# A change to a kernel

A Trainium2 kernel in Tile for eight cores. Each change is traced through the code before it is run; then its result is given, and at the end why.

## The inputs

From the reference program:

~~~python
kernel_name = 'mk_sandwich_d2_jaxref_r8_bbb123'
~~~

The reference program's inputs, by name, type and shape, before any split over the cores:

~~~text
L0_attn_x: bfloat16 [8, 512, 128]
L0_attn_wq: bfloat16 [128, 128]
L0_attn_bq: bfloat16 [128]
L0_attn_wk: bfloat16 [128, 128]
L0_attn_bk: bfloat16 [128]
L0_attn_wv: bfloat16 [128, 128]
L0_attn_bv: bfloat16 [128]
L0_attn_wo: bfloat16 [128, 128]
L0_attn_bo: bfloat16 [128]
L0_ffn_W_fc: bfloat16 [512, 128]
L0_ffn_ln_w: bfloat16 [512]
L0_ffn_ln_b: bfloat16 [512]
L0_ffn_W_proj: bfloat16 [128, 512]
L1_attn_Wq: bfloat16 [16, 128, 64]
L1_attn_Wk: bfloat16 [16, 128, 64]
L1_attn_Wv: bfloat16 [16, 128, 64]
L1_attn_Wo: bfloat16 [1024, 128]
L1_attn_gamma: bfloat16 [128]
L1_attn_beta: bfloat16 [128]
L1_ffn_Wq: bfloat16 [128, 128]
L1_ffn_bq: bfloat16 [128]
L1_ffn_Wk: bfloat16 [128, 128]
L1_ffn_bk: bfloat16 [128]
L1_ffn_Wv: bfloat16 [128, 128]
L1_ffn_bv: bfloat16 [128]
L1_ffn_Wo: bfloat16 [128, 128]
L1_ffn_bo: bfloat16 [128]
L1_ffn_router_w: bfloat16 [128, 1]
L1_ffn_router_b: bfloat16 [1]
L1_ffn_W1: bfloat16 [4, 128, 512]
L1_ffn_b1: bfloat16 [4, 512]
L1_ffn_W2: bfloat16 [4, 512, 128]
L1_ffn_b2: bfloat16 [4, 128]
L1_ffn_ln1_g: bfloat16 [128]
L1_ffn_ln1_b: bfloat16 [128]
L1_ffn_ln2_g: bfloat16 [128]
L1_ffn_ln2_b: bfloat16 [128]
~~~

## The kernel

This version passes the check below.

~~~python
from concourse import mybir
import concourse.bass as bass
dt = mybir.dt
A = mybir.AluOpType
F = mybir.ActivationFunctionType
ET = mybir.EngineType
X = mybir.AxisListType.X
BF = dt.bfloat16
FP = dt.float32
NT = 4
SC8 = 8.0 ** -0.5
SC64 = 0.125
Z_HI = 1e30
Z_LO = 1e-30
LAT = {"A": 80, "V": 130, "P": 110, "E": 210}
WARM = 8000.0
TICK = 3413.0
DUTY = 0.5
TABLE = 1283
def input_shard_spec():
    return {"L0_attn_x": (("core_a", "core_b", "hbm"), None, None)}
def V(d, n=False):
    return ("op", "V", d, n, None)
def PL(d, n=False):
    return ("op", "P", d, n, None)
def PE(d, n=False, w=1.0):
    return ("op", "E", d, n, w)
def AC(d, n=False, tab=None):
    return ("op", "A", d, n, tab)
class Task:
    def __init__(self, gen, prio):
        self.gen, self.prio, self.t, self.all = gen, prio, 0.0, 0.0
        self.req = None
class Order:
    def __init__(self, banks, slots, limits, filler):
        self.filler = filler
        self.pe = []
        self.slots = [[0.0, t] for t in slots]
        self.halves = [[[0.0, b[:, 0:512]], [0.0, b[:, 512:1024]]] for b in banks]
        self.full = banks
        self.lim = limits
        self.used = {k: 0 for k in limits}
        self.held = {}
        self.free = {"A": 0.0, "V": 0.0, "P": 0.0, "E": 0.0}
        self.ev = {}
        self.tab = "E"
        self.tasks = []
        self.now = 0.0
        self.log = []
    def add(self, gen, prio):
        t = Task(gen, prio)
        self.tasks.append(t)
        self.resume(t, None)
    def resume(self, t, val):
        try:
            t.req = t.gen.send(val)
        except StopIteration:
            t.req = None
            self.tasks.remove(t)
    def take(self, kind, now):
        busy = {id(h) for hs in self.held.values() for h in hs}
        if kind == "S":
            for i in sorted(range(len(self.full)), key=lambda i: max(h[0] for h in self.halves[i])):
                hs = self.halves[i]
                if not any(id(h) in busy for h in hs):
                    b = self.full[i]
                    self.held[id(b)] = hs
                    return max(h[0] for h in hs), b
            return None
        fr = [(id(hs[1 - k]) not in busy, max(h[0], now), i, k) for i, hs in enumerate(self.halves)
              for k, h in enumerate(hs) if id(h) not in busy]
        if not fr:
            return None
        _, ft, i, k = min(fr)
        h = self.halves[i][k]
        self.held[id(h[1])] = [h]
        return ft, h[1]
    def settle(self, force):
        moved = True
        while moved:
            moved = False
            for t in sorted(self.tasks, key=lambda t: t.prio):
                r = t.req
                while r is not None and t in self.tasks:
                    k = r[0]
                    if k == "wait":
                        if not all(n in self.ev for n in r[1]):
                            break
                        t.t = max([t.t] + [self.ev[n] for n in r[1]])
                        self.resume(t, None)
                    elif k == "slot":
                        if not self.slots or (t.t > self.now + 1500 and not force):
                            break
                        self.slots.sort(key=lambda b: b[0])
                        ft, b = self.slots.pop(0)
                        t.t = max(t.t, ft)
                        self.resume(t, b)
                    elif k == "unslot":
                        self.slots.append([t.t, r[1]])
                        self.resume(t, None)
                    elif k == "set":
                        self.ev[r[1]] = t.t
                        self.resume(t, None)
                    elif k == "sync":
                        t.t = max(t.t, t.all)
                        self.resume(t, None)
                    elif k == "bank":
                        if self.used[r[1]] >= self.lim[r[1]] or (t.t > self.now + 200 and not force):
                            break
                        got = self.take(r[1], t.t)
                        if got is None:
                            break
                        self.used[r[1]] += 1
                        t.t = max(t.t, got[0])
                        self.resume(t, got[1])
                    elif k == "free":
                        self.used[r[1]] -= 1
                        for h in self.held.pop(id(r[2])):
                            h[0] = t.t
                        self.resume(t, None)
                    else:
                        break
                    moved = True
                    r = t.req
    def keep_warm(self, t0):
        if "zer" not in self.ev or t0 < self.ev["zer"] or self.free["E"] > t0 - 40:
            return False
        self.pe = [p for p in self.pe if p[0] > t0 - TICK]
        if sum(p[1] for p in self.pe) > (DUTY if t0 > WARM else 1.0) * TICK:
            return False
        busy = {id(h) for hs in self.held.values() for h in hs}
        fr = [h for hs in self.halves for h in hs if id(h) not in busy and h[0] < t0 - 300]
        if not fr:
            return False
        h = min(fr, key=lambda h: h[0])
        d = 215 if t0 > WARM else 427
        self.filler(h[1])
        self.free["E"] = t0 + d
        self.pe.append((t0, d))
        self.log.append((t0, d, "E", 99))
        return True
    def run(self):
        while self.tasks:
            self.settle(False)
            cands = {}
            for t in self.tasks:
                r = t.req
                if r[0] == "op":
                    cands.setdefault(r[1], []).append((t, r[2], r[4]))
                elif r[0] == "any":
                    e = min(r[1], key=lambda e: max(self.free[e], t.t) + r[1][e])
                    cands.setdefault(e, []).append((t, r[1][e], None))
            if not cands:
                self.settle(True)
                if not any(t.req[0] in ("op", "any") for t in self.tasks):
                    if self.tasks:
                        raise RuntimeError("stuck: " + str([(t.prio, t.req) for t in self.tasks]))
                continue
            best = None
            for e, cs in cands.items():
                t0 = max(self.free[e], min(c[0].t for c in cs))
                if best is None or t0 < best[0]:
                    best = (t0, e)
            t0, e = best
            if self.keep_warm(t0):
                continue
            c = min((c for c in cands[e] if c[0].t <= t0), key=lambda c: (c[0].prio, c[0].t))
            t, dur, tab = c
            start = t0
            if e == "E":
                dur *= 0.55 if start > WARM else 1.0
                self.pe.append((start, dur * tab))
            elif tab is not None and tab != self.tab:
                start += TABLE
                self.tab = tab
            fin = start + dur
            self.free[e] = fin
            self.log.append((start, dur, e, t.prio))
            self.now = t0
            nodep = t.req[0] == "op" and t.req[3]
            t.all = max(t.all, fin + LAT[e])
            t.t = max(t.t, start) if nodep else max(t.t, fin + LAT[e])
            self.resume(t, e)
class Net:
    def __init__(self, tc, ins, pools, banks):
        self.tc = tc
        self.nc = tc.nc
        self.ins = ins
        self.c, self.w, self.s, self.bp, self.pt = pools
        self.banks = banks
        self.k = 0
    def load(self):
        nc, c, ins = self.nc, self.c, self.ins
        W = self.W = {}
        xr = ins["L0_attn_x"].rearrange("b (t p) d -> p (b t) d", p=128)
        self.xin = [c.tile([128, 128], BF, name=f"xin{t}") for t in range(NT)]
        def ld(key, shape, src, eng=None):
            tl = c.tile(shape, BF, name="w_" + key)
            (eng or nc.sync).dma_start(out=tl[:], in_=src)
            W[key] = tl
        def col(key, name, eng=None):
            ld(key, [128, 1], ins[name].rearrange("(p o) -> p o", o=1), eng)
        def bc(key, name, n):
            src = ins[name]
            if len(src.shape) == 2:
                src = src.rearrange("a b -> (a b)")
            ld(key, [128, n], src.rearrange("(o n) -> o n", o=1).broadcast_to([128, n]))
        nc.sync.dma_start(out=self.xin[0][:], in_=xr[:, 0, :])
        nc.scalar.dma_start(out=self.xin[1][:], in_=xr[:, 1, :])
        ld("wk", [128, 128], ins["L0_attn_wk"][:, :])
        ld("wq", [128, 128], ins["L0_attn_wq"][:, :], nc.scalar)
        col("bk", "L0_attn_bk")
        col("bq", "L0_attn_bq", nc.scalar)
        nc.sync.dma_start(out=self.xin[2][:], in_=xr[:, 2, :])
        ld("wv", [128, 128], ins["L0_attn_wv"][:, :], nc.scalar)
        bc("bv", "L0_attn_bv", 128)
        nc.scalar.dma_start(out=self.xin[3][:], in_=xr[:, 3, :])
        ld("wfc", [128, 4, 128], ins["L0_ffn_W_fc"].rearrange("(c p) d -> p c d", p=128))
        ld("wo", [128, 128], ins["L0_attn_wo"][:, :])
        ld("wpj", [128, 4, 128], ins["L0_ffn_W_proj"].rearrange("o (c p) -> o c p", p=128))
        self.bz = c.tile([128, 2816], BF, name="bz")
        ro = 0
        self.brow, self.bsrc = {}, []
        for key, name, n in (("bo", "L0_attn_bo", 128), ("b2o", "L1_ffn_bo", 128), ("b2", "L1_ffn_b2", 512), ("b1", "L1_ffn_b1", 2048)):
            src = ins[name]
            if len(src.shape) == 2:
                src = src.rearrange("a b -> (a b)")
            self.bsrc.append((ro, n, src.rearrange("(o n) -> o n", o=1)))
            self.brow[key] = self.bz[:, ro:ro + n]
            ro += n
        self.ld, self.col, self.bc = ld, col, bc
    def load_late(self):
        nc, ins = self.nc, self.ins
        ld, col, bc = self.ld, self.col, self.bc
        ld("lnw", [128, 4], ins["L0_ffn_ln_w"].rearrange("(c p) -> p c", p=128))
        ld("lnb", [128, 4], ins["L0_ffn_ln_b"].rearrange("(c p) -> p c", p=128))
        for k in "qkv":
            ld("w1" + k, [128, 16, 64], ins["L1_attn_W" + k].rearrange("h d e -> d h e"))
        ld("w1o", [128, 8, 128], ins["L1_attn_Wo"].rearrange("(c p) d -> p c d", p=128))
        bc("gam", "L1_attn_gamma", 128)
        bc("bet", "L1_attn_beta", 128)
        for k in "qkvo":
            ld("w2" + k, [128, 128], ins["L1_ffn_W" + k][:, :])
        col("b2q", "L1_ffn_bq")
        col("b2k", "L1_ffn_bk")
        bc("b2v", "L1_ffn_bv", 128)
        bc("rw", "L1_ffn_router_w", 128)
        bc("rb", "L1_ffn_router_b", 1)
        for k in ("ln1_g", "ln1_b", "ln2_g", "ln2_b"):
            bc(k, "L1_ffn_" + k, 128)
        ld("W1", [128, 4, 512], ins["L1_ffn_W1"].rearrange("e d f -> d e f"))
        ld("W2", [128, 16, 128], ins["L1_ffn_W2"].rearrange("e (c p) d -> p (e c) d", p=128))
    def rows(self):
        for ro, n, src in self.bsrc:
            self.nc.sync.dma_start(out=self.bz[0:1, ro:ro + n], in_=src)
    def alloc_consts(self):
        c = self.c
        self.sts = [c.tile([128, 9], FP, name=f"st{i}") for i in range(20)]
        self.sti = [0, 0]
        self.nhalf = c.tile([128, 1], FP, name="nhalf")
        self.idf = c.tile([128, 128], FP, name="idf")
        self.idb = c.tile([128, 128], BF, name="idb")
        self.hm = c.tile([128, 4, 128], BF, name="hm")
        self.ones = c.tile([128, 128], BF, name="ones")
        self.onef = c.tile([128, 128], FP, name="onef")
        self.zer = c.tile([128, 512], BF, name="zer")
        self.e0 = c.tile([128, 128], BF, name="e0")
        self.io4 = c.tile([128, 4], FP, name="io4")
        self.rz = c.tile([128, 192], FP, name="rz")
        self.rbf = c.tile([128, 1], FP, name="rbf")
        self.warm = c.tile([128, 1], FP, name="warm")
        self.av = [c.tile([128, 16, 9], BF, name=f"ava{t}") for t in range(NT)]
        self.bv = [c.tile([128, 16, 65], BF, name=f"bva{t}") for t in range(NT)]
        self.cv = [c.tile([128, 16, 9], BF, name=f"cva{t}") for t in range(NT)]
    def consts_v(self):
        nc = self.nc
        yield V(60)
        nc.vector.memset(self.nhalf[:], -0.5)
        yield ("set", "nh")
        for i in range(4):
            yield from self.st_init(i)
        yield ("set", "st")
        yield V(200, True)
        nc.vector.memset(self.ones[:], 1.0)
        yield V(300, True)
        nc.vector.memset(self.zer[:], 0.0)
        yield ("set", "zer")
        for t in range(NT):
            yield V(60, True)
            nc.vector.memset(self.av[t][:, :, 8:9], 1.0)
        yield ("set", "av")
        yield ("wait", ["h1"])
        yield V(100)
        h4 = self.c.tile([128, 4], FP, name="h4")
        nc.vector.tensor_reduce(out=h4[:], in_=self.h1[:].rearrange("p (g m) -> p m g", m=4), axis=X, op=A.add)
        yield AC(520)
        nc.scalar.activation(out=self.hm[:], in_=h4[:].unsqueeze(2).broadcast_to([128, 4, 128]), func=F.Copy)
        yield ("set", "hm")
        for i in range(4, 20):
            yield from self.st_init(i)
        yield ("set", "st2")
    def st_init(self, i):
        nc, st = self.nc, self.sts[i]
        yield V(60, True)
        nc.vector.memset(st[:, 6:8], 0.0)
        yield V(60, True)
        nc.vector.memset(st[:, 8:9], 128 * (1e-3 if i >= 16 else 1e-5))
    def table(self):
        yield ("wait", ["nh"])
        yield AC(1500)
        self.nc.scalar.activation(out=self.warm[:], in_=self.nhalf[:], func=F.Exp)
    def consts_p(self):
        nc, c = self.nc, self.c
        yield PL(200)
        nc.gpsimd.memset(self.idf[:], 1.0)
        yield PL(200)
        nc.gpsimd.affine_select(out=self.idf[:], in_=self.idf[:], pattern=[[1, 128]], compare_op=A.is_equal,
                                fill=0.0, base=0, channel_multiplier=-1)
        yield PL(180)
        nc.gpsimd.tensor_copy(out=self.idb[:], in_=self.idf[:])
        yield ("set", "id")
        h1 = self.h1 = c.tile([128, 16], FP, name="h1")
        yield PL(60)
        nc.gpsimd.memset(h1[:], 1.0)
        yield PL(100)
        nc.gpsimd.affine_select(out=h1[:], in_=h1[:], pattern=[[-8, 16]], compare_op=A.is_ge,
                                fill=0.0, base=0, channel_multiplier=1)
        yield PL(100)
        nc.gpsimd.affine_select(out=h1[:], in_=h1[:], pattern=[[8, 16]], compare_op=A.is_ge,
                                fill=0.0, base=7, channel_multiplier=-1)
        yield ("set", "h1")
        yield PL(200)
        nc.gpsimd.memset(self.e0[:], 0.0)
        yield PL(100)
        nc.gpsimd.memset(self.e0[0:1, :], 1.0)
        for h in range(2):
            yield PL(750)
            nc.gpsimd.memset(self.bz[:, h * 1408:h * 1408 + 1408].bitcast(FP), 0.0)
        self.rows()
        self.load_late()
        yield ("set", "late")
        yield PL(200)
        nc.gpsimd.memset(self.onef[:], 1.0)
        for e in range(4):
            yield PL(60)
            nc.gpsimd.memset(self.io4[:, e:e + 1], float(e))
        for t in range(NT):
            yield PL(80)
            nc.gpsimd.memset(self.bv[t][:, :, 64:65], 1.0)
            yield PL(80)
            nc.gpsimd.memset(self.cv[t][:, :, 8:9], 1.0)
        yield ("wait", ["c0"])
        yield PL(124)
        nc.gpsimd.tensor_copy(out=self.rbf[:], in_=self.W["rb"][:])
    def ffn_weights(self):
        nc, c, W = self.nc, self.c, self.W
        self.q = {}
        yield ("wait", ["id", "fw", "late"])
        for key in ("wfc", "wpj"):
            if key == "wpj":
                yield ("wait", ["a3"])
            w = W[key]
            rs = c.tile([128, 1], FP, name="rs" + key)
            ab = self.bp.tile([128, 512], BF, name="ab")
            wf = w[:].rearrange("p a b -> p (a b)")
            yield AC(480)
            nc.scalar.activation(out=ab[:], in_=wf, func=F.Abs, accum_out=rs[:])
            ps = yield ("bank", "M")
            yield PE(50)
            nc.tensor.matmul(out=ps[:, 0:1], lhsT=self.onef[:], rhs=rs[:], start=True, stop=True)
            th = c.tile([128, 2], FP, name="th" + key)
            yield V(70)
            nc.vector.tensor_scalar(out=th[:, 0:1], in0=ps[:, 0:1], scalar1=0.5 / 65536, scalar2=0.5e-6, op0=A.mult, op1=A.add)
            yield ("free", "M", ps)
            yield V(70)
            nc.vector.tensor_scalar(out=th[:, 1:2], in0=th[:, 0:1], scalar1=-1.0, scalar2=None, op0=A.mult)
            ng = self.bp.tile([128, 512], BF, name="ng")
            yield V(263)
            nc.vector.tensor_scalar(out=ng[:], in0=wf, scalar1=th[:, 1:2], scalar2=None, op0=A.is_lt)
            tq = c.tile([128, 4, 128], BF, name="tq" + key)
            yield V(600)
            nc.vector.scalar_tensor_tensor(out=tq[:].rearrange("p a b -> p (a b)"), in0=wf,
                                           scalar=th[:, 0:1], in1=ng[:], op0=A.is_gt, op1=A.subtract)
            bk = yield ("bank", "M")
            pb = bk.bitcast(BF)
            yield PE(400)
            for k in range(4):
                nc.tensor.transpose(out=pb[:, k * 128:(k + 1) * 128], in_=tq[:, k, :], identity=self.idb[:])
            tt = c.tile([128, 4, 128], BF, name="tt" + key)
            yield from self.copy(tt[:].rearrange("p a b -> p (a b)"), pb[:, 0:512], 512, True)
            yield ("free", "M", bk)
            self.q[key] = tt
            yield ("set", key)
        lwf = c.tile([128, 4], FP, name="lwf")
        yield V(70)
        nc.vector.tensor_copy(out=lwf[:], in_=W["lnw"][:])
        wps = c.tile([128, 4, 129], BF, name="wps")
        yield PL(60)
        nc.gpsimd.memset(wps[:, :, 128:129], 1.0)
        lbb = c.tile([128, 4, 128], BF, name="lbb")
        for k in range(4):
            yield V(130)
            nc.vector.tensor_scalar(out=wps[:, k, 0:128], in0=self.q["wpj"][:, k, :], scalar1=lwf[:, k:k + 1], scalar2=None, op0=A.mult)
            yield V(130)
            nc.vector.tensor_scalar(out=lbb[:, k, :], in0=self.ones[:], scalar1=W["lnb"][:, k:k + 1], scalar2=None, op0=A.mult)
        self.wps = wps
        ub = c.tile([128, 2, 128], FP, name="ub")
        ps = yield ("bank", "M")
        yield PE(900)
        for k in range(4):
            nc.tensor.matmul(out=ps[:, 0:128], lhsT=self.ones[:], rhs=wps[:, k, 0:128], start=(k == 0), stop=(k == 3))
        for k in range(4):
            nc.tensor.matmul(out=ps[:, 128:256], lhsT=lbb[:, k, :], rhs=self.q["wpj"][:, k, :], start=(k == 0), stop=(k == 3),
                             skip_group_check=True)
        yield from self.copy(ub[:].rearrange("p a b -> p (a b)"), ps[:, 0:256], 256)
        yield ("free", "M", ps)
        self.u, self.bb = ub[:, 0, :], ub[:, 1, :]
        yield ("set", "ffw")
    def copy(self, out, src, n, bf=False):
        e = yield ("any", {"V": 65 + n * (0.52 if bf else 1.04), "A": 52 + n / 1.2})
        if e == "V":
            self.nc.vector.tensor_copy(out=out, in_=src)
        else:
            self.nc.scalar.activation(out=out, in_=src, func=F.Copy)
    def stats(self, src, eps):
        nc, s = self.nc, self.s
        if eps == 1e-3:
            st = self.sts[16 + self.sti[1] % 4]
            self.sti[1] += 1
        else:
            st = self.sts[self.sti[0] % 16]
            self.sti[0] += 1
        yield V(202)
        nc.vector.bn_stats(out=st[:, 0:6], in_=src)
        mv = s.tile([128, 2], FP, name="mv")
        yield V(78)
        nc.vector.bn_aggr(out=mv[:], in_=st[:])
        r = yield from self.rstd(mv[:, 1:2])
        return mv[:, 0:1], r
    def rstd(self, var):
        r = self.s.tile([128, 1], FP, name="r")
        yield PL(505)
        self.nc.gpsimd.tensor_tensor(out=r[:], in0=var, in1=self.nhalf[:], op=A.pow)
        return r[:, 0:1]
    def norm(self, out, src, m, r):
        yield V(256)
        self.nc.vector.tensor_scalar(out=out, in0=src, scalar1=m, scalar2=r, op0=A.subtract, op1=A.mult)
    def resid_ln(self, x, src, name):
        nc, s = self.nc, self.s
        t0, n0 = x
        m, r = yield from self.stats(src, 1e-5)
        no = self.w.tile([128, 1], FP, name=name + "n")
        yield PL(70, True)
        nc.gpsimd.tensor_tensor(out=no[:], in0=m, in1=r, op=A.mult)
        if n0 is not None:
            yield PL(70, True)
            nc.gpsimd.tensor_tensor(out=no[:], in0=no[:], in1=n0, op=A.add)
        to = self.w.tile([128, 128], FP, name=name)
        yield V(263)
        nc.vector.scalar_tensor_tensor(out=to[:], in0=src, scalar=r, in1=t0, op0=A.mult, op1=A.add)
        return to[:], no[:, 0:1]
    def transpose_b(self, src_bf, name):
        nc = self.nc
        bk = yield ("bank", "M")
        pb = bk.bitcast(BF)
        yield PE(107)
        nc.tensor.transpose(out=pb[:, 0:128], in_=src_bf, identity=self.idb[:])
        o = self.w.tile([128, 128], BF, name=name)
        yield from self.copy(o[:], pb[:, 0:128], 128, True)
        yield ("free", "M", bk)
        return o
    def transpose_f(self, src, name):
        nc = self.nc
        bk = yield ("bank", "M")
        yield PE(213)
        nc.tensor.transpose(out=bk[:, 0:128], in_=src, identity=self.idf[:])
        o = self.w.tile([128, 128], BF, name=name)
        yield from self.copy(o[:], bk[:, 0:128], 128)
        yield ("free", "M", bk)
        return o
    def qkv8(self, xT, pre, t):
        nc, W = self.nc, self.W
        p = "w" if pre == "a" else "w2"
        b = "b" if pre == "a" else "b2"
        va = (self.av if pre == "a" else self.cv)[t]
        ps = yield ("bank", "M")
        yield PE(321)
        nc.tensor.matmul(out=ps[:, 0:128], lhsT=W[p + "q"][:], rhs=xT[:], start=True, stop=True)
        nc.tensor.matmul(out=ps[:, 128:256], lhsT=W[p + "k"][:], rhs=xT[:], start=True, stop=True)
        nc.tensor.matmul(out=ps[:, 256:384], lhsT=xT[:], rhs=W[p + "v"][:], start=True, stop=True)
        kT = self.w.tile([128, 128], BF, name=f"{pre}kT{t}")
        yield V(230, True)
        nc.vector.tensor_scalar(out=kT[:], in0=ps[:, 128:256], scalar1=W[b + "k"][:, 0:1], scalar2=None, op0=A.add)
        qm = self.w.tile([128, 4, 128], BF, name=f"{pre}qm{t}")
        yield V(640, True)
        nc.vector.scalar_tensor_tensor(out=qm[:], in0=ps[:, 0:128].unsqueeze(1).broadcast_to([128, 4, 128]),
                                       scalar=W[b + "q"][:, 0:1], in1=self.hm[:], op0=A.add, op1=A.mult)
        yield ("sync",)
        yield V(200)
        nc.vector.tensor_tensor(out=va[:, :, 0:8], in0=ps[:, 256:384].rearrange("p (h e) -> p h e", e=8),
                                in1=W[b + "v"][:].rearrange("p (h e) -> p h e", e=8), op=A.add)
        yield ("free", "M", ps)
        return qm, kT, va
    def opened(self, key):
        nc = self.nc
        if key not in self.ost:
            self.ost[key] = True
            n = self.on[key]
            o = yield ("bank", "O")
            yield PE(30 + n * 0.6)
            nc.tensor.matmul(out=o[:, 0:n], lhsT=self.zer[:, 0:128], rhs=self.zer[:, 0:n], start=True, stop=False, skip_group_check=True)
            self.o[key] = o
            yield ("set", f"open{key}")
        else:
            yield ("wait", [f"open{key}"])
        return self.o[key]
    def unit8(self, ok, off, q, k, r, diag, waits, done):
        nc = self.nc
        yield ("wait", waits)
        pt = yield ("slot",)
        sp = yield ("bank", "S")
        qm, kT, va = self.qkv[q][0], self.qkv[k][1], self.qkv[k][2]
        yield PE(450, w=0.5)
        for i in range(2):
            r0 = 32 * (2 * r + i)
            nc.tensor.matmul(out=sp[:, i * 512:i * 512 + 512], lhsT=kT[r0:r0 + 32, :],
                             rhs=qm[r0:r0 + 32, :, :].rearrange("p a b -> p (a b)"), start=True, stop=True)
        yield AC(904, False, "E")
        nc.scalar.activation(out=pt[:].rearrange("p a b -> p (a b)"), in_=sp[:], func=F.Exp, scale=SC8)
        yield ("free", "S", sp)
        if diag:
            yield PL(1060)
            nc.gpsimd.affine_select(out=pt[:], in_=pt[:], pattern=[[0, 8], [1, 128]], compare_op=A.is_ge,
                                    fill=0.0, base=0, channel_multiplier=-1)
        o = yield from self.opened(ok)
        yield PE(300, w=0.25)
        for i in range(8):
            h = r * 8 + i
            nc.tensor.matmul(out=o[:, off + h * 9:off + h * 9 + 9], lhsT=pt[:, i, :], rhs=va[:, h, :], start=False,
                             stop=False, skip_group_check=True)
        yield ("unslot", pt)
        yield ("set", done)
    def finish8(self, o, off, rzo):
        nc = self.nc
        ov = o[:, off:off + 144].rearrange("p (h e) -> p h e", e=9)
        rz = self.rz[:, rzo:rzo + 16]
        yield V(165)
        nc.vector.reciprocal(out=rz.unsqueeze(2), in_=ov[:, :, 8:9])
        at = self.s.tile([128, 128], BF, name="at")
        yield V(202)
        nc.vector.tensor_tensor(out=at[:].rearrange("p (h e) -> p h e", e=8), in0=ov[:, :, 0:8],
                                in1=rz.unsqueeze(2).broadcast_to([128, 16, 8]), op=A.mult)
        return at
    def project8(self, at, wo, bias, res):
        nc = self.nc
        ps = yield ("bank", "M")
        pb = ps.bitcast(BF)
        yield PE(107)
        nc.tensor.transpose(out=pb[:, 512:640], in_=at[:], identity=self.idb[:])
        aT = self.w.tile([128, 128], BF, name="aT" + str(self.nk()))
        yield from self.copy(aT[:], pb[:, 512:640], 128, True)
        yield PE(214 if res is None else 641)
        nc.tensor.matmul(out=ps[:, 0:128], lhsT=self.e0[:], rhs=bias, start=True, stop=False)
        if res is not None:
            nc.tensor.matmul(out=ps[:, 0:128], lhsT=self.idf[:], rhs=res, start=False, stop=False)
        nc.tensor.matmul(out=ps[:, 0:128], lhsT=aT[:], rhs=wo[:], start=False, stop=True)
        return ps
    def nk(self):
        self.k = (self.k + 1) % 4
        return self.k
    def l0_pre(self, t):
        yield ("wait", ["st", f"x{t}"])
        xin = self.xin[t]
        m, r = yield from self.stats(xin[:], 1e-5)
        xn = self.s.tile([128, 128], BF, name="xnb")
        yield from self.norm(xn[:], xin[:], m, r)
        yield ("wait", ["id"])
        xT = yield from self.transpose_b(xn[:], f"xTa{t}")
        yield ("wait", ["hm", "av"])
        self.qkv[("a", t)] = yield from self.qkv8(xT, "a", t)
        yield ("set", f"a{t}")
    def l0_post(self, t):
        nc = self.nc
        yield ("wait", [f"A{t}.{j}.{r}" for j in range(t + 1) for r in range(2)])
        o, off = self.o[("a", t // 3)], 144 * (t % 3)
        yield ("wait", ["st2"])
        at = yield from self.finish8(o, off, t * 16)
        yield ("set", f"fa{t}")
        if t >= 2:
            yield ("wait", [f"fa{k}" for k in range(3 * (t // 3), t + 1)])
            yield ("free", "O", o)
        ps = yield from self.project8(at, self.W["wo"], self.brow["bo"], None)
        self.x1[t] = yield from self.resid_ln((self.xin[t][:], None), ps[:, 0:128], f"x1_{t}")
        yield ("free", "M", ps)
        x1 = self.x1[t][0]
        m, r = yield from self.stats(x1, 1e-5)
        xn = self.s.tile([128, 128], BF, name="xnb")
        yield from self.norm(xn[:], x1, m, r)
        fT = yield from self.transpose_b(xn[:], f"fT{t}")
        yield ("wait", ["wfc"])
        ps = yield ("bank", "M")
        yield PE(428)
        for k in range(4):
            nc.tensor.matmul(out=ps[:, k * 128:(k + 1) * 128], lhsT=self.q["wfc"][:, k, :], rhs=fT[:], start=True, stop=True)
        self.gp[t] = ps
        yield ("set", f"gp{t}")
    def l0_gelu(self, ts):
        nc = self.nc
        yield ("wait", [f"gp{t}" for t in ts])
        for t in ts:
            g = self.w.tile([128, 4, 128], BF, name=f"g{t}")
            yield AC(478, True, "G")
            nc.scalar.activation(out=g[:].rearrange("p a b -> p (a b)"), in_=self.gp[t], func=F.Gelu)
            self.g[t] = g
        yield ("sync",)
        for t in ts:
            yield ("free", "M", self.gp[t])
            yield ("set", f"g{t}")
    def l0_ffn(self, t):
        nc, s = self.nc, self.s
        yield ("wait", [f"g{t}", "ffw"])
        g = self.g[t]
        ps = yield ("bank", "M")
        yield PE(430, True)
        for k in range(4):
            nc.tensor.matmul(out=ps[:, 0:129], lhsT=g[:, k, :], rhs=self.wps[:, k, :], start=(k == 0), stop=(k == 3))
        g2 = self.bp.tile([128, 4, 128], BF, name="g2")
        yield V(330)
        nc.vector.tensor_tensor(out=g2[:], in0=g[:], in1=g[:], op=A.mult)
        nm = s.tile([128, 1], FP, name="nm")
        yield V(70, True)
        nc.vector.tensor_scalar(out=nm[:], in0=ps[:, 128:129], scalar1=-1.0 / 512, scalar2=None, op0=A.mult)
        yield PE(110)
        for k in range(4):
            nc.tensor.matmul(out=ps[:, 129:130], lhsT=g2[:, k, :], rhs=self.ones[:, 0:1], start=False, stop=(k == 3), skip_group_check=True)
        e2 = s.tile([128, 1], FP, name="e2")
        yield V(70)
        nc.vector.tensor_scalar(out=e2[:], in0=ps[:, 129:130], scalar1=1.0 / 512, scalar2=1e-5, op0=A.mult, op1=A.add)
        var = s.tile([128, 1], FP, name="var")
        yield V(70)
        nc.vector.scalar_tensor_tensor(out=var[:], in0=nm[:], scalar=nm[:, 0:1], in1=e2[:], op0=A.mult, op1=A.subtract, reverse1=True)
        t1 = s.tile([128, 128], FP, name="t1")
        yield V(263, True)
        nc.vector.scalar_tensor_tensor(out=t1[:], in0=self.u, scalar=nm[:, 0:1], in1=ps[:, 0:128], op0=A.mult, op1=A.add)
        r = yield from self.rstd(var[:])
        yield ("sync",)
        yield ("free", "M", ps)
        y = s.tile([128, 128], FP, name="y")
        yield V(263)
        nc.vector.scalar_tensor_tensor(out=y[:], in0=t1[:], scalar=r, in1=self.bb, op0=A.mult, op1=A.add)
        self.x2[t] = yield from self.resid_ln(self.x1[t], y[:], f"x2_{t}")
        W = self.W
        m, r = yield from self.stats(self.x2[t][0], 1e-5)
        xn = self.w.tile([128, 128], FP, name=f"xn3_{t}")
        yield from self.norm(xn[:], self.x2[t][0], m, r)
        self.xn3[t] = xn
        xT = yield from self.transpose_f(xn[:], f"xT3{t}")
        res = []
        for k in "qk":
            o = self.w.tile([128, 8, 128], BF, name=f"b{k}T{t}")
            res.append(o)
        va = self.bv[t]
        self.b[t] = (res[0], res[1], va)
        for hf in range(2):
            for i in range(2):
                yield from self.proj64("qk"[i], hf, xT, res[i])
            yield ("sync",)
            yield ("set", f"b{t}.{hf}")
        wv = W["w1v"][:].rearrange("p h e -> p (h e)")
        for hf in range(2):
            ps = yield ("bank", "M")
            yield PE(428)
            nc.tensor.matmul(out=ps, lhsT=xT[:], rhs=wv[:, hf * 512:(hf + 1) * 512], start=True, stop=True)
            yield from self.copy(va[:, hf * 8:hf * 8 + 8, 0:64], ps.rearrange("p (h e) -> p h e", e=64), 512)
            yield ("free", "M", ps)
            yield ("set", f"bv{t}.{hf}")
    def proj64(self, k, hf, xT, o):
        nc = self.nc
        wv = self.W["w1" + k][:].rearrange("p h e -> p (h e)")
        ps = yield ("bank", "M")
        yield PE(428)
        for i in range(4):
            cc = hf * 4 + i
            nc.tensor.matmul(out=ps[:, i * 128:(i + 1) * 128], lhsT=wv[:, cc * 128:(cc + 1) * 128], rhs=xT[:], start=True, stop=True)
        yield from self.copy(o[:, hf * 4:hf * 4 + 4, :].rearrange("p a b -> p (a b)"), ps, 512)
        yield ("free", "M", ps)
    def unit64(self, t, entries, name, waits):
        nc = self.nc
        yield ("wait", waits)
        slot = yield ("slot",)
        sp = yield ("bank", "S")
        qT = self.b[t][0]
        n = len(entries)
        yield PE(107 * n)
        for i, (j, cc) in enumerate(entries):
            for sd in range(2):
                nc.tensor.matmul(out=sp[:, sd * 512 + i * 128:sd * 512 + (i + 1) * 128], lhsT=self.b[j][1][64 * sd:64 * sd + 64, cc, :],
                                 rhs=qT[64 * sd:64 * sd + 64, cc, :], start=True, stop=True)
        pt = slot[:].rearrange("p (a b) c -> p a b c", a=2)
        yield AC(52 + n * 213, False, "E")
        nc.scalar.activation(out=pt[:, :, 0:n, :].rearrange("p a b c -> p a (b c)"),
                             in_=sp[:].rearrange("p (a b) -> p a b", a=2)[:, :, 0:n * 128], func=F.Exp, scale=SC64)
        yield ("free", "S", sp)
        d = [i for i, (j, cc) in enumerate(entries) if j == t]
        if d:
            a, b = d[0], d[-1] + 1
            assert d == list(range(a, b))
            yield PL(60 + 256 * (b - a))
            nc.gpsimd.affine_select(out=pt[:, :, a:b, :], in_=pt[:, :, a:b, :], pattern=[[0, 2], [0, b - a], [1, 128]],
                                    compare_op=A.is_ge, fill=0.0, base=0, channel_multiplier=-1)
        hqs = sorted({cc // 2 for j, cc in entries})
        yield ("wait", [f"bv{j}.{cc // 4}" for j, cc in entries])
        os = {}
        for hq in hqs:
            os[hq] = yield from self.opened(("b", t, hq))
        yield PE(108 * n + 60)
        for i, (j, cc) in enumerate(entries):
            o = os[cc // 2]
            for sd in range(2):
                hl = (cc % 2) * 2 + sd
                nc.tensor.matmul(out=o[:, hl * 65:hl * 65 + 65], lhsT=pt[:, sd, i, :], rhs=self.b[j][2][:, cc * 2 + sd, :],
                                 start=False, stop=False, skip_group_check=True)
        yield ("unslot", slot)
        yield ("set", name)
    def plan64(self, t):
        out = []
        for P in range(2):
            ccs = range(P * 4, P * 4 + 4)
            if t == 0:
                us = [[(0, cc) for cc in ccs]]
            elif t == 2:
                us = [[(j, cc) for j in (0, 1) for cc in ccs[0:2]], [(j, cc) for j in (0, 1) for cc in ccs[2:4]], [(2, cc) for cc in ccs]]
            else:
                us = [[(j, cc) for j in (j0, j0 + 1) for cc in ccs[h:h + 2]] for h in (0, 2) for j0 in range(0, t + 1, 2)]
            out.append(us)
        return out
    def l1_tasks(self, sch, t, prio):
        done = [[], [], [], []]
        for hq in range(4):
            self.on[("b", t, hq)] = 260
        for P, us in enumerate(self.plan64(t)):
            for ui, ent in enumerate(us):
                nm = f"B{t}.{P}.{ui}"
                for hq in {cc // 2 for j, cc in ent}:
                    done[hq].append(nm)
                sch.add(self.unit64(t, ent, nm, [f"b{j}.{P}" for j in {j for j, cc in ent} | {t}]), prio)
        self.at1[t] = self.w.tile([128, 16, 64], BF, name=f"at1_{t}")
        for hq in range(4):
            sch.add(self.l1_norm(t, hq, done[hq]), prio - 1)
        sch.add(self.l1_post(t), 3 + t)
    def l1_norm(self, t, hq, waits):
        nc = self.nc
        yield ("wait", waits)
        o = self.o[("b", t, hq)]
        at = self.at1[t]
        ov = o[:, 0:260].rearrange("p (h e) -> p h e", e=65)
        rzo = 64 + t * 16 + hq * 4
        rz = self.rz[:, rzo:rzo + 4]
        yield V(100)
        nc.vector.reciprocal(out=rz.unsqueeze(2), in_=ov[:, :, 64:65])
        yield V(335)
        nc.vector.tensor_tensor(out=at[:, hq * 4:hq * 4 + 4, :], in0=ov[:, :, 0:64],
                                in1=rz.unsqueeze(2).broadcast_to([128, 4, 64]), op=A.mult)
        yield ("free", "O", o)
        yield ("set", f"N{t}.{hq}")
    def l1_post(self, t):
        nc, s, W = self.nc, self.s, self.W
        av = self.at1[t][:].rearrange("p h e -> p (h e)")
        ps = aT = None
        for hf in range(2):
            yield ("wait", [f"N{t}.{2 * hf}", f"N{t}.{2 * hf + 1}"])
            bk = yield ("bank", "M")
            pb = bk.bitcast(BF)
            yield PE(428)
            for k in range(4):
                nc.tensor.transpose(out=pb[:, k * 128:(k + 1) * 128], in_=av[:, (hf * 4 + k) * 128:(hf * 4 + k + 1) * 128], identity=self.idb[:])
            aT = self.w.tile([128, 512], BF, name=f"aT1_{t}_{hf}")
            yield from self.copy(aT[:], pb[:, 0:512], 512, True)
            yield ("free", "M", bk)
            if hf == 0:
                ps = yield ("bank", "M")
                yield PE(427)
                nc.tensor.matmul(out=ps[:, 0:128], lhsT=self.idf[:], rhs=self.xn3[t][:], start=True, stop=False)
            yield PE(428)
            for k in range(4):
                nc.tensor.matmul(out=ps[:, 0:128], lhsT=aT[:, k * 128:(k + 1) * 128], rhs=W["w1o"][:, hf * 4 + k, :], start=False, stop=(hf == 1 and k == 3))
        y = ps[:, 0:128]
        m, r = yield from self.stats(y, 1e-3)
        z = yield from self.affine(y, m, r, W["gam"][:], W["bet"][:], "z")
        yield ("free", "M", ps)
        self.x3[t] = yield from self.resid_ln(self.x2[t], z[:], f"x3_{t}")
        m, r = yield from self.stats(self.x3[t][0], 1e-5)
        xn = self.w.tile([128, 128], FP, name=f"xn4_{t}")
        yield from self.norm(xn[:], self.x3[t][0], m, r)
        u3 = self.w.tile([128, 128], FP, name=f"u3_{t}")
        yield PL(430, True)
        nc.gpsimd.tensor_scalar(out=u3[:], in0=self.x3[t][0], scalar1=self.x3[t][1], scalar2=None, op0=A.subtract)
        self.u3[t] = u3
        self.xn4[t] = xn
        xT = yield from self.transpose_f(xn[:], f"xT4{t}")
        self.qkv[("c", t)] = yield from self.qkv8(xT, "c", t)
        yield ("set", f"c{t}")
    def affine(self, y, m, r, g, b, name):
        nc, s = self.nc, self.s
        t1 = s.tile([128, 128], FP, name="t1")
        yield V(263)
        nc.vector.scalar_tensor_tensor(out=t1[:], in0=y, scalar=m, in1=g, op0=A.subtract, op1=A.mult)
        z = s.tile([128, 128], FP, name=name)
        yield V(263)
        nc.vector.scalar_tensor_tensor(out=z[:], in0=t1[:], scalar=r, in1=b, op0=A.mult, op1=A.add)
        return z
    def l2_post(self, t, res):
        nc, s, W = self.nc, self.s, self.W
        yield ("wait", [f"C{t}.{j}.{r}" for j in range(4) for r in range(2)])
        o, off = self.o[("c", t // 3)], 144 * (t % 3)
        at = yield from self.finish8(o, off, 128 + t * 16)
        ps = yield from self.project8(at, W["w2o"], self.brow["b2o"], self.xn4[t][:])
        y = ps[:, 0:128]
        m, r = yield from self.stats(y, 1e-5)
        xp = yield from self.affine(y, m, r, W["ln1_g"][:], W["ln1_b"][:], "xp")
        yield ("free", "M", ps)
        xT = yield from self.transpose_f(xp[:], f"xT5{t}")
        self.xT5[t] = xT
        self.xp[t] = xp
        yield ("set", f"xp{t}")
        h = self.w.tile([128, 16, 128], BF, name=f"h{t}")
        for hf in range(2):
            sp = yield ("bank", "S")
            yield PE(1712)
            for i in range(8):
                ec = hf * 8 + i
                e, cc = divmod(ec, 4)
                nc.tensor.matmul(out=sp[:, i * 128:(i + 1) * 128], lhsT=self.brow["b1"][:, ec * 128:(ec + 1) * 128], rhs=self.e0[:], start=True, stop=False)
                nc.tensor.matmul(out=sp[:, i * 128:(i + 1) * 128], lhsT=W["W1"][:, e, cc * 128:(cc + 1) * 128], rhs=xT[:], start=False, stop=True)
            hv = h[:, hf * 8:hf * 8 + 8, :].rearrange("p a b -> p (a b)")
            en = yield ("any", {"V": 1131, "A": 904})
            if en == "A":
                nc.scalar.activation(out=hv, in_=sp[:], func=F.Relu)
            else:
                nc.vector.tensor_scalar(out=hv, in0=sp[:], scalar1=0.0, scalar2=None, op0=A.max)
            yield ("free", "S", sp)
        ps = yield ("bank", "M")
        yield PE(2140)
        nc.tensor.matmul(out=ps, lhsT=self.e0[:], rhs=self.brow["b2"], start=True, stop=False, skip_group_check=True)
        for ec in range(16):
            e = ec // 4
            nc.tensor.matmul(out=ps[:, e * 128:(e + 1) * 128], lhsT=h[:, ec, :], rhs=W["W2"][:, ec, :], start=False, stop=(ec % 4 == 3), skip_group_check=True)
        yield ("wait", [f"oh{t}"])
        oh = self.oh[t]
        acc = xp
        for e in range(4):
            nx = s.tile([128, 128], FP, name="acc")
            yield V(263)
            nc.vector.scalar_tensor_tensor(out=nx[:], in0=ps[:, e * 128:(e + 1) * 128], scalar=oh[:, e:e + 1], in1=acc[:], op0=A.mult, op1=A.add)
            acc = nx
        yield ("free", "M", ps)
        m, r = yield from self.stats(acc[:], 1e-5)
        z = yield from self.affine(acc[:], m, r, W["ln2_g"][:], W["ln2_b"][:], "z")
        m, r = yield from self.stats(z[:], 1e-5)
        n = s.tile([128, 128], FP, name="n")
        yield from self.norm(n[:], z[:], m, r)
        yield V(202)
        nc.vector.tensor_tensor(out=res[:, t, :], in0=n[:], in1=self.u3[t][:], op=A.add)
    def router(self, t):
        nc, s, W = self.nc, self.s, self.W
        yield ("wait", [f"xp{t}"])
        xp = self.xp[t]
        kt = s.tile([128, 128], FP, name="kt")
        key = s.tile([128, 1], FP, name="key")
        yield V(280)
        nc.vector.tensor_tensor_reduce(out=kt[:], in0=xp[:], in1=W["rw"][:], op0=A.mult, op1=A.add, scale=1.0,
                                       scalar=self.rbf[:, 0:1], accum_out=key[:])
        ki = s.tile([128, 1], dt.int32, name="ki")
        yield V(69)
        nc.vector.tensor_copy(out=ki[:], in_=key[:])
        gt = s.tile([128, 1], FP, name="gt")
        yield V(69)
        nc.vector.tensor_tensor(out=gt[:], in0=ki[:], in1=key[:], op=A.is_gt)
        fl = s.tile([128, 1], dt.int32, name="fl")
        yield V(69)
        nc.vector.tensor_tensor(out=fl[:], in0=ki[:], in1=gt[:], op=A.subtract)
        yield V(69)
        nc.vector.tensor_scalar(out=fl[:], in0=fl[:], scalar1=3, scalar2=None, op0=A.bitwise_and)
        ef = s.tile([128, 1], FP, name="ef")
        yield V(69)
        nc.vector.tensor_copy(out=ef[:], in_=fl[:])
        oh = s.tile([128, 4], FP, name="oh")
        yield V(131)
        nc.vector.tensor_scalar(out=oh[:], in0=self.io4[:], scalar1=ef[:, 0:1], scalar2=None, op0=A.is_equal)
        self.oh[t] = oh
        yield ("set", f"oh{t}")
    def filler(self, bank):
        self.nc.tensor.matmul(out=bank, lhsT=self.zer[:, 0:128], rhs=self.zer[:], start=True, stop=True)
    def fresh(self):
        for k in ("gp", "x1", "g", "x2", "xn3", "b", "x3", "u3", "xn4", "xT5", "xp", "oh", "at1"):
            setattr(self, k, [None] * NT)
        self.qkv, self.o, self.ost, self.on = {}, {}, {}, {}
    def run(self, res):
        self.fresh()
        self.alloc_consts()
        nc = self.nc
        sch = Order(self.banks, self.pt, {"S": 2, "O": 3, "M": 4}, self.filler)
        self.sch = sch
        for t in range(NT):
            sch.ev[f"x{t}"] = 2200.0 + 150 * t
        sch.ev["fw"] = 7000.0
        sch.add(self.consts_v(), 0)
        sch.add(self.consts_p(), 0)
        sch.add(self.table(), 0)
        for t in range(NT):
            sch.add(self.l0_pre(t), 1 + t)
        sch.add(self.ffn_weights(), 8)
        for t in range(NT):
            for j in range(t + 1):
                for r in range(2):
                    sch.add(self.unit8(("a", t // 3), 144 * (t % 3), ("a", t), ("a", j), r, j == t, [f"a{t}", f"a{j}"], f"A{t}.{j}.{r}"), 10 + t)
            sch.add(self.l0_post(t), 3 + t)
        sch.add(self.l0_gelu((0, 1)), 0)
        sch.add(self.l0_gelu((2, 3)), 0)
        for t in range(NT):
            sch.add(self.l0_ffn(t), 3 + t)
            self.l1_tasks(sch, t, 20 + 2 * t)
        for k in "ac":
            self.on[(k, 0)], self.on[(k, 1)] = 432, 144
        for t in range(NT):
            for j in range(NT):
                for r in range(2):
                    pr = 30 + max(t, j) if max(t, j) < 3 else (34 + t if t < 3 else 38)
                    sch.add(self.unit8(("c", t // 3), 144 * (t % 3), ("c", t), ("c", j), r, False, [f"c{t}", f"c{j}"], f"C{t}.{j}.{r}"), pr)
            sch.add(self.l2_post(t, res), 9 + t)
            sch.add(self.router(t), 9.5 + t)
        sch.run()
        print('PRED', max(sch.free.values()))
def kernel(tc, ins, outs):
    nc = tc.nc
    out = outs[0]
    with (
        tc.sbuf_pool(name="c", bufs=1) as c,
        tc.sbuf_pool(name="w", bufs=1) as w,
        tc.sbuf_pool(name="s", bufs=8) as s,
        tc.sbuf_pool(name="bp", bufs=2) as bp,
        tc.psum_pool(name="pp", bufs=1) as pp,
    ):
        banks = [pp.tile([128, 1024], FP, name=f"bank{i}") for i in range(4)]
        pt = [c.tile([128, 8, 128], BF, name=f"pt{i}") for i in range(10)]
        net = Net(tc, ins, (c, w, s, bp, pt), banks)
        res = c.tile([128, NT, 128], BF, name="res")
        net.load()
        with tc.manual_schedule(engines={ET.PE, ET.Activation, ET.DVE, ET.Pool}):
            net.run(res)
        every = c.tile([128, 8, NT * 128], BF, name="every")
        with tc.collective(replica_groups=[list(range(8))], shared_outs=[every[:]], sems=1) as cc:
            (recv,) = cc.sems
            cc.remote_dma_broadcast_einops(every[:], res[:].rearrange("p t d -> p (t d)"), remote_sem=recv, repeat="R p f -> S p R f")
            cc.wait_inc(recv, 16, acquire=[every[:]])
        ov = out.rearrange("b (t p) d -> p b t d", p=128)
        for b in range(8):
            eng = nc.sync if b % 2 == 0 else nc.scalar
            eng.dma_start(out=ov[:, b, :, :], in_=every[:, b, :].rearrange("p (t d) -> p t d", t=NT))
~~~

## The check

Each version is built for the chip and then run in the instruction-level simulator with its race detector on. The run must end, and the outputs must be finite and agree with the reference within bounds. A version can fail by a data race, a semaphore race, a deadlock, NaN or inf, wrong values, a read of memory that it has not written, or a refusal by the build. The simulator fills memory that was never written with NaN and refuses most reads of bytes that still belong to an earlier tile. Tile gives a tile its slot at its first write; tiles of one tag take their slots in the order in which the code first writes them, while other ready work may be reordered; a deadlock over slots is found when the kernel is built.

## Change 1, to the kernel above

~~~diff
--- before.py
+++ after.py
@@ -260,7 +260,7 @@
         self.nhalf = c.tile([128, 1], FP, name="nhalf")
         self.idf = c.tile([128, 128], FP, name="idf")
         self.idb = c.tile([128, 128], BF, name="idb")
-        self.hm = c.tile([128, 4, 128], BF, name="hm")
+        self.hm = c.tile([128, 16, 128], BF, name="hm")
         self.ones = c.tile([128, 128], BF, name="ones")
         self.onef = c.tile([128, 128], FP, name="onef")
         self.zer = c.tile([128, 512], BF, name="zer")
@@ -290,11 +290,10 @@
             nc.vector.memset(self.av[t][:, :, 8:9], 1.0)
         yield ("set", "av")
         yield ("wait", ["h1"])
-        yield V(100)
-        h4 = self.c.tile([128, 4], FP, name="h4")
-        nc.vector.tensor_reduce(out=h4[:], in_=self.h1[:].rearrange("p (g m) -> p m g", m=4), axis=X, op=A.add)
-        yield AC(520)
-        nc.scalar.activation(out=self.hm[:], in_=h4[:].unsqueeze(2).broadcast_to([128, 4, 128]), func=F.Copy)
+        for i in range(2):
+            yield AC(905, True)
+            nc.scalar.activation(out=self.hm[:, 8 * i:8 * i + 8, :], in_=self.h1[:, 8 * i:8 * i + 8].unsqueeze(2).broadcast_to([128, 8, 128]), func=F.Copy)
+        yield ("sync",)
         yield ("set", "hm")
         for i in range(4, 20):
             yield from self.st_init(i)
@@ -491,10 +490,14 @@
         kT = self.w.tile([128, 128], BF, name=f"{pre}kT{t}")
         yield V(230, True)
         nc.vector.tensor_scalar(out=kT[:], in0=ps[:, 128:256], scalar1=W[b + "k"][:, 0:1], scalar2=None, op0=A.add)
-        qm = self.w.tile([128, 4, 128], BF, name=f"{pre}qm{t}")
-        yield V(640, True)
-        nc.vector.scalar_tensor_tensor(out=qm[:], in0=ps[:, 0:128].unsqueeze(1).broadcast_to([128, 4, 128]),
-                                       scalar=W[b + "q"][:, 0:1], in1=self.hm[:], op0=A.add, op1=A.mult)
+        qb = self.w.tile([128, 128], BF, name=f"{pre}qb{t}")
+        yield V(258)
+        nc.vector.tensor_scalar(out=qb[:], in0=ps[:, 0:128], scalar1=W[b + "q"][:, 0:1], scalar2=None, op0=A.add)
+        qm = self.w.tile([128, 16, 128], BF, name=f"qm{t}")
+        for i in range(2):
+            yield V(602, True)
+            nc.vector.tensor_tensor(out=qm[:, 8 * i:8 * i + 8, :], in0=qb[:].unsqueeze(1).broadcast_to([128, 8, 128]),
+                                    in1=self.hm[:, 8 * i:8 * i + 8, :], op=A.mult)
         yield ("sync",)
         yield V(200)
         nc.vector.tensor_tensor(out=va[:, :, 0:8], in0=ps[:, 256:384].rearrange("p (h e) -> p h e", e=8),
@@ -520,11 +523,10 @@
         pt = yield ("slot",)
         sp = yield ("bank", "S")
         qm, kT, va = self.qkv[q][0], self.qkv[k][1], self.qkv[k][2]
-        yield PE(450, w=0.5)
+        yield PE(854)
         for i in range(2):
-            r0 = 32 * (2 * r + i)
-            nc.tensor.matmul(out=sp[:, i * 512:i * 512 + 512], lhsT=kT[r0:r0 + 32, :],
-                             rhs=qm[r0:r0 + 32, :, :].rearrange("p a b -> p (a b)"), start=True, stop=True)
+            nc.tensor.matmul(out=sp[:, i * 512:i * 512 + 512], lhsT=kT[:],
+                             rhs=qm[:, 8 * r + 4 * i:8 * r + 4 * i + 4, :].rearrange("p a b -> p (a b)"), start=True, stop=True)
         yield AC(904, False, "E")
         nc.scalar.activation(out=pt[:].rearrange("p a b -> p (a b)"), in_=sp[:], func=F.Exp, scale=SC8)
         yield ("free", "S", sp)
@@ -823,7 +825,7 @@
         self.xT5[t] = xT
         self.xp[t] = xp
         yield ("set", f"xp{t}")
-        h = self.w.tile([128, 16, 128], BF, name=f"h{t}")
+        h = self.w.tile([128, 16, 128], BF, name=f"h{t % 2}")
         for hf in range(2):
             sp = yield ("bank", "S")
             yield PE(1712)
~~~

### Trace

1. Hunks in order.
 - `hm` grows from [128,4,128] to [128,16,128] in pool `c`.
 - `consts_v` drops `h4` and its reduce, and two ScalarE copies now fill `hm` from `self.h1`.
 - `qkv8` adds a bf16 `qb` under tag `{pre}qb{t}`. `qm` becomes [128,16,128] under tag `qm{t}`, without `pre`, and is built by two VectorE products.
 - `unit8` contracts over all 128 partitions, with slices of 4 heads and PE weight 1.0.
 - `l2_post` renames `h{t}` to `h{t % 2}` in pool `w`, whose `bufs=1`.

2. Mask values. `h1` is memset to 1 and then selected with p − 8c ≥ 0 and 7 − p + 8c ≥ 0, so column c is 1 exactly for p in [8c, 8c+7]. Trip i=0 copies columns 0..7 and i=1 copies 8..15, so all 16 slabs are written. Each input is `[128,8]` unsqueezed and broadcast to [128,8,128], and the output slice has the same shape. `yield ("wait", ["h1"])` precedes both copies, and `self.h1` is assigned before `("set", "h1")`. Both are marked nodep, but `("sync",)` raises the task time to `t.all` before `set hm`. `h4` has no other reader.

3. Scores. Is the full contraction the same product? For head h the old code used quadrant h // 4 and slab h % 4, and `h4[p, m]` summed `h1` over columns 4g+m, so partition p kept the head p // 8 inside its quadrant. Now slab h is zero outside partitions 8h..8h+7, so kT.T @ qm over 128 rows gives the same eight terms plus zeros.
 - r=0, i=0 takes slabs 0..3; r=0, i=1 takes 4..7; r=1, i=1 takes 12..15.
 - The output half i still holds heads 8r+4i..+3, and the consumer uses `h = r * 8 + i` with `pt[:, i, :]`. The numbering agrees.
 - `qb` rounds q + bq to bf16 before a product with 0 or 1. The old result was rounded to bf16 after that product, so the values match.

4. Operand rules. `qb` reads `ps[:, 0:128]` with a [128,1] SBUF scalar, so it has one PSUM input. The two products read only SBUF, all starting at partition 0, so their quadrants agree. Each matmul moves 512 columns of bf16 and writes 512 fp32, which is one 2 KiB bank per i. Formerly the two matmuls used different row tiles; now both span the array, so the Trainium skill's PSUM warning on row tiles into one bank has nothing to bite on here.

5. Neighbours in `qkv8`. kT at 230 is nodep and qb at 258 is not, so the products start after qb. `va` follows `sync` and is the last read of `ps`, with `free` after it. A VectorE read-after-write of `qb` needs a semaphore, and the automatic tracker sees `qb` as an ordinary tile.

6. Tag `qm{t}`. Can the "c" tile be written while an "a" reader is still to be issued? `self.qkv[q][0]` with q=("a",t) is read only in units A{t}.j.r. `l0_post(t)` waits for every A{t}.j.r, for example all eight for t=3. It produces x1, then `gp`, `g`, x2 and the B units. `l1_post(t)` needs N{t}.* from those before it calls `qkv8(xT, "c", t)`. Every reader is therefore issued before the new first write, and its result lies upstream of that write. For t=0 the chain is A0.0.0, A0.0.1, x1, x2, B0, c0; the same holds at t=3. The sharing is ordered.

7. Space, in bytes per partition, counting 32-byte rounding.
 - Pool `c`: inputs and weights 29664 (W1 and W2 8192, w1q/k/v 6144, bz 5632 and the rest). Constants 19776, with `hm` at 4096. FFN tiles 7360, `pt` 20480, `res` 1024, `every` 8192. Sum 86496.
 - Pool `w`: residuals 6528, transposes 5120, kT 2048, qm 4×4096=16384, qb 2048, aT 1024, g 4096, xn3 2048, bq/bk 16384, at1 8192, aT1 8192, xn4 and u3 4096, h 2×4096=8192. Sum 84352.
 - Pool `s`: 4448 per set × 8 = 35584. Pool `bp`: 3072 × 2 = 6144.
 - Total 212576 against about 212,800, so it fits with about 250 left. The skill calls the limit approximate, and any hidden builder constant is unseen. Four `h` buffers would not have fitted, which explains the rename.

8. Tag `h{t % 2}`. Is the last read of `h` by t=0 issued before the first write by t=2? The reader is the `PE(2140)` group, `lhsT=h[:, ec, :]`; the writer is the Relu into `hv` with hf=0. No `wait` in `l2_post(2)` names anything of `l2_post(0)`, so only the `Order` model's times decide. An inversion would make h2's first write wait for a matmul issued later, and a cycle could close, for example through h0's second Relu standing behind it on the same engine.

9. Times. The units with j=3 have priorities 34, 35, 36 for t=0, 1, 2 and 38 for t=3, at about 904 ns of ScalarE each. With C0 complete at T, C2 completes about four units later, T+3.8 us or more. `l2_post` spends about 4.3 us up to its first S request: finish8 0.63, transpose and copy 0.53, projection 0.56, stats 1.16, affine 0.79, transpose_f 0.65.
 - t=0: first half 1.15 us of PE and about 1.1 us of Relu, then the second half the same, with S waits. Its final PE group starts around T+9.5 to T+10.5.
 - t=2: first Relu at about T+9.3 with no contention at all.

10. That bare estimate is too close to close on numbers, so contention decides. `settle` serves tasks in order of `prio`, and t=0 has 9 against 11, on S banks, VectorE, ScalarE and PE. Limit `"S": 2` is shared with units and with `l2_post(1)` at priority 10, which requests S between them. VectorE also carries stats, routers and Relus of t=0 and t=1 before those of t=2. One thing pulls back: after a Relu, `t.t > self.now + 200` makes t=0's second request lapse while a unit may take the freed bank. The delays fall more heavily on t=2, but the printed code gives no strict guarantee.

11. For t=1 and t=3 the gap is wide: C3 has eight units at priority 38 after C1, at least 9 us beyond T+1.9, so h1 is read out first.

12. Weighing. Mask, scores, `qm{t}` reuse and operand legality close. Two risks remain: the margin of about 250 bytes (build refusal) and the `h0` reuse, whose failure would be a slot deadlock found at build. The riskiest new access is the t=2 Relu into tag `h0`. No event closes it; `sorted(self.tasks, key=lambda t: t.prio)` and the later C2 units favour it. If the order holds, Tile's release of the earlier tile makes the write wait for the matmuls. The forecast is a pass, with deadlock as the main alternative.

Verdict before the run: it passes the check (chance of passing: 66 in 100).

### Result

The version deadlocked.

~~~text
concourse.bass_interp.DeadlockException: Deadlock detected!
Tile h0_2212 (needed by I-2316, InstActivation from kernel.py::840) is waiting for a slot of tag 'h0' (without tag= or offset=, a tile's tag is its name) of pool 'w' (bufs=1); all of that tag's slots are held by h0_2107.
If the tiles on a line above must be live at the same time, raise bufs= for their tag or give some of them another tag.
Core 0, ins I-2319, InstActivation from kernel.py::840 deadlocked waiting for instruction I-2316, InstActivation from kernel.py::840 to start in instruction I-2319
Core 0, ins I-2320, InstMatmult from kernel.py::835 deadlocked waiting for instruction I-2316, InstActivation from kernel.py::840 to complete in instruction I-2320
Core 0, ins I-2321, InstMatmult from kernel.py::836 deadlocked waiting for instruction I-2316, InstActivation from kernel.py::840 to complete in instruction I-2321
Core 0, ins I-2321, InstMatmult from kernel.py::836 deadlocked waiting for instruction I-2320, InstMatmult from kernel.py::835 to start in instruction I-2321
Core 0, ins I-2322, InstMatmult from kernel.py::835 deadlocked waiting for instruction I-2316, InstActivation from kernel.py::840 to complete in instruction I-2322
Core 0, ins I-2322, InstMatmult from kernel.py::835 deadlocked waiting for instruction I-2321, InstMatmult from kernel.py::836 to start in instruction I-2322
Core 0, ins I-2323, InstMatmult from kernel.py::836 deadlocked waiting for instruction I-2316, InstActivation from kernel.py::840 to complete in instruction I-2323
Core 0, ins I-2323, InstMatmult from kernel.py::836 deadlocked waiting for instruction I-2321, InstMatmult from kernel.py::836 to start in instruction I-2323
Core 0, ins I-2323, InstMatmult from kernel.py::836 deadlocked waiting for instruction I-2322, InstMatmult from kernel.py::835 to start in instruction I-2323
Core 0, ins I-2324, InstMatmult from kernel.py::835 deadlocked waiting for instruction I-2316, Ins
~~~

## Trying a fix

Step 8 found this fault: `h0_2212` is the t=2 tile, `h0_2107` the t=0 one, and I-2316 is the Relu placed before t=0's `lhsT=h[:, ec, :]` matmuls. This repair orders that reader first, and does so for t=1 and t=3 too.

~~~diff
--- before.py
+++ after.py
@@ -826,4 +826,6 @@
         self.xp[t] = xp
         yield ("set", f"xp{t}")
+        if t >= 2:
+            yield ("wait", [f"hr{t - 2}"])
         h = self.w.tile([128, 16, 128], BF, name=f"h{t % 2}")
         for hf in range(2):
@@ -848,4 +850,5 @@
             e = ec // 4
             nc.tensor.matmul(out=ps[:, e * 128:(e + 1) * 128], lhsT=h[:, ec, :], rhs=W["W2"][:, ec, :], start=False, stop=(ec % 4 == 3), skip_group_check=True)
+        yield ("set", f"hr{t}")
         yield ("wait", [f"oh{t}"])
         oh = self.oh[t]
~~~

The event is set only after all sixteen readers have been emitted, so the later tile's first Relu follows them in code order. The waiting task holds no S or M bank there, and the earlier `l2_post` never depends on the later one, so `Order` should not become stuck. The total of 212576 bytes against about 212,800 is unchanged and remains the main risk, together with a reuse of another tag that the first deadlock hid. Chance of passing: 87 in 100.

The patched version passed the check.

The run confirms that ordering the `h` readers before the reused tag's next write ends the deadlock, and that the build accepts the space; the patched version was not run on a chip. It cures the fault; the later task's first `PE(1712)` group, which does not touch `h`, is now also emitted only after the earlier readers. The printed lines do not show which t owns `h0_2107` or where its readers stand, so the first paragraph of the try rests on left-out lines there; that this wait alone ends the deadlock bears its reading out. The wait between t=1 and t=3 was not tested alone, so the run does not show that this pair needs it.

## Why change 1 failed

The rule: a tile gets its slot at its first write, and every access of the slot's previous tile must be able to finish before that. The blocked slot is from the message; the shared tag and `bufs=1` are in the code. Before the change `name=f"h{t}"` gave each t its own tag, so `Order`, which knows nothing of these slots, could emit the groups in any order. With the shared tag, I-2316 waits for the slot, the printed matmuls I-2320 to I-2323 wait for I-2316 directly or through one another, and a reader of `h0_2107` emitted behind them can never run and free the slot.

On a chip. The build stops while the instructions are being ordered, so no program exists and nothing reaches a chip.

The trace in hindsight. Step 8 asked the right question and step 9's numbers already pointed to the answer: t=0's final group at "T+9.5 to T+10.5", t=2's first Relu at "about T+9.3". Taken as they stand, these put the write before the last read, though the first figure includes S waits and the second is "with no contention at all"; they could not support a pass. Step 10 set them aside with "The delays fall more heavily on t=2", although it found "no strict guarantee", and step 12 leaned on priority.

Step 10 weighed S banks, VectorE, ScalarE and PE, but no M bank. The reading group follows another request, `ps = yield ("bank", "M")`, with limit 4, sharing halves with S and O, which can only delay the read further. The missing event noted in step 8, together with these estimates, should have weighed against a pass; the patched version adds that event.

Step 12's other risk, the margin of about 250 bytes, did not materialise: the patched version changes no tile and was accepted by the build.

To carry over. When an edit makes two tasks of a hand-ordered schedule share a one-buffer tag, look for an event or resource grant that forces the first task's last read ahead of the second's first write. If only modelled times and priorities separate them, and the estimates overlap, nothing rules the inversion out, and a deadlock deserves at least as much weight as a pass.
